# A change to a kernel

A Trainium2 kernel in raw Bass. Each change is traced through the code before it is run; then its result is given, and at the end why.

## The inputs

The reference program's inputs, by name, type and shape:

~~~text
x: float32 [16, 128, 128]
ctx_1024: float32 [16, 128, 128]
L0_xattn_igate_w: float32 [8, 384]
L0_xattn_igate_b: float32 [8]
L0_xattn_fgate_w: float32 [8, 384]
L0_xattn_fgate_b: float32 [8]
L0_xattn_ln_scale: float32 [128]
L0_ffn_k0: bool [256, 512]
L0_ffn_k1: bool [512, 512]
L0_ffn_k2: bool [512, 128]
L0_ffn_s0: float32 []
L0_ffn_s1: float32 []
L0_ffn_s2: float32 []
~~~

## The kernel

This version passes the check below.

~~~python
from contextlib import ExitStack
import concourse.bass as bass
from concourse import mybir
F32 = mybir.dt.float32
F16 = mybir.dt.float16
U8 = mybir.dt.uint8
ALU = mybir.AluOpType
ACT = mybir.ActivationFunctionType
B, S, D = 16, 128, 128
NH = 8
DH = D // NH
GB = 4
NG = B // GB
FG = 2
NF = B // FG
FFN_LAG = 5
SLOTS = B + FFN_LAG + 2
F = 512
FT = F // 128
FU = 2
FB = 3
LAST = 2 * FT // FU
VW = 32
ONE = DH
TOK = FG * S
XR = 3 * GB
LN_EPS = 1e-5
EPS = 1e-6
LOWEST = -3.0e38
DIRECT = 2
NEVER = 1e30
QK_SCALE = 1.0 / DH ** 0.5
X2_SCALE = 2.0 ** 12
W0_SCALE = 2.0 ** -4
W1_SCALE = 2.0 ** -9
OUT_SCALE = 8.0 / (X2_SCALE * W0_SCALE * W1_SCALE)
def ffn_of_slot(n):
    f, r = divmod(n - FFN_LAG, FG)
    early, late = (([(f - 1, 3)], [(f, 0), (f, 1)]), ([(f - 1, LAST)], [(f, 2)]))[r]
    return tuple([(i, m) for i, m in part if 0 <= i < NF] for part in (early, late))
SUMS = [at for n in range(SLOTS) for part in ffn_of_slot(n) for at in part]
HIDDEN_SUMS = [at for at in SUMS if at[1] < LAST]
def sums_to(f, m):
    return SUMS.index((f, m)) + 1
def hidden_to(f, m):
    return HIDDEN_SUMS.index((f, m)) + 1
def xattn_ffn(nc, x, ctx_in, igate_w, igate_b, fgate_w, fgate_b, ln_scale, k0, k1, k2, s0, s1, s2, running_max, out):
    with ExitStack() as stack:
        def sb(name, shape, dt=F32):
            return stack.enter_context(nc.sbuf_tensor(name, shape, dt))
        def ps(name, shape, dt=F32):
            return stack.enter_context(nc.psum_tensor(name, shape, dt))
        def sem(name):
            return stack.enter_context(nc.semaphore(name))
        ident = sb("ident", [128, 128])
        ident16 = sb("ident16", [128, 128], F16)
        gate_rows = sb("gate_rows", [2 * NH, 3 * D])
        wq = sb("wq", [128, 2, VW])
        wkv = sb("wkv", [128, 2, VW])
        bias_in = sb("bias_in", [NH, 2])
        gate_b = sb("gate_b", [128, 2])
        lns = sb("lns", [128, D])
        above = sb("above", [128, S])
        minus_half = sb("minus_half", [128, 1])
        s_in = sb("s_in", [128, 3])
        s_work = sb("s_work", [128, 8])
        k0_in = sb("k0_in", [128, 2, F], U8)
        k1_in = sb("k1_in", [128, FT, F], U8)
        k2_in = sb("k2_in", [128, FT, D], U8)
        w0 = sb("w0", [128, F], F16)
        w1 = sb("w1", [128, FT, F], F16)
        w2 = sb("w2", [128, FT, D], F16)
        xs = sb("xs", [128, B, D])
        cs_in = sb("cs_in", [128, B, D])
        vals = sb("vals", [128, 2, GB, NH, VW])
        xn = sb("xn", [128, 2 * GB, D])
        st_q = sb("st_q", [128, GB, 6])
        mv_q = sb("mv_q", [128, GB, 2])
        ve_q = sb("ve_q", [128, GB])
        rs_q = sb("rs_q", [128, GB])
        qcT = sb("qcT", [128, 2, GB, 2, S])
        q_heads = sb("q_heads", [128, 2, GB, NH, S])
        f_min = sb("f_min", [128, S])
        f_abs = sb("f_abs", [128, S])
        f_exp = sb("f_exp", [128, S])
        f_ln = sb("f_ln", [128, S])
        cumf = sb("cumf", [128, S])
        a_row = sb("a_row", [128, S])
        max_row = sb("max_row", [128, 2, S])
        m_row = sb("m_row", [128, S])
        aT = sb("aT", [128, 2, GB, VW])
        em = sb("em", [128, 2, GB, VW])
        maxb = sb("maxb", [128, 2, GB, NH, S])
        dmat = sb("dmat", [128, 2, NH, S])
        cmat = sb("cmat", [128, 2, NH, S])
        oT = sb("oT", [128, 2, 2, S])
        den = sb("den", [128, 2, NH])
        hatt = sb("hatt", [128, 2, D])
        st_h = sb("st_h", [128, 2, 6])
        mv_h = sb("mv_h", [128, 2, 2])
        ve_h = sb("ve_h", [128, 2])
        rs_h = sb("rs_h", [128, 2])
        hsc = sb("hsc", [128, 2, D])
        x1 = sb("x1", [128, XR, D])
        st_x = sb("st_x", [128, 2, 6])
        mv_x = sb("mv_x", [128, 2, 2])
        ve_x = sb("ve_x", [128, 2])
        rs_x = sb("rs_x", [128, 2])
        x2 = sb("x2", [128, 2, D])
        x2p = sb("x2p", [128, 2, 2, D], F16)
        x2T = sb("x2T", [128, 2, 2, TOK], F16)
        h1 = sb("h1", [128, FT, 2, TOK], F16)
        h2 = sb("h2", [128, FT, 2, TOK], F16)
        outb = sb("outb", [128, 2, FG, D])
        pG = ps("pG", [128, 4, S])
        pS = ps("pS", [128, NH, S])
        pO = ps("pO", [128, 4, S])
        pX = ps("pX", [128, 2, 2, TOK], F16)
        pF = [ps(f"pF{i}", [128, 2, TOK], F32) for i in range(FB)]
        ctx_loaded = [sem(f"ctx_loaded{g}") for g in range(NG)]
        x_loaded = [sem(f"x_loaded{g}") for g in range(NG)]
        gatew_loaded = sem("gatew_loaded")
        ffnw_loaded = sem("ffnw_loaded")
        lns_loaded = sem("lns_loaded")
        consts_ready = sem("consts_ready")
        q_heads_cleared = sem("q_heads_cleared")
        cleared = sem("cleared")
        gatew_turned = sem("gatew_turned")
        gatew_ready = sem("gatew_ready")
        ffnw_ready = sem("ffnw_ready")
        q_stats = sem("q_stats")
        q_rstd = sem("q_rstd")
        xn_ready = sem("xn_ready")
        vals_ready = sem("vals_ready")
        turned = sem("turned")
        turned_out = sem("turned_out")
        gates_ready = sem("gates_ready")
        f_min_ready = sem("f_min_ready")
        f_ln_ready = sem("f_ln_ready")
        max_ready = sem("max_ready")
        m_ready = sem("m_ready")
        am_turned = sem("am_turned")
        am_ready = sem("am_ready")
        max_stored = sem("max_stored")
        max_spread = [[sem(f"max_spread{p}{j}") for j in range(GB)] for p in range(2)]
        heads_spread = [sem(f"heads_spread{p}") for p in range(2)]
        scores_ready = sem("scores_ready")
        exp_ready = sem("exp_ready")
        direct_spread = sem("direct_spread")
        direct_masked = sem("direct_masked")
        masked = sem("masked")
        c_ready = sem("c_ready")
        pv_ready = sem("pv_ready")
        oT_ready = sem("oT_ready")
        o_turned = sem("o_turned")
        o_read = sem("o_read")
        h_stats = sem("h_stats")
        h_centre = sem("h_centre")
        h_rstd = sem("h_rstd")
        x_stats = sem("x_stats")
        x_rstd = sem("x_rstd")
        x1_ready = sem("x1_ready")
        x2_ready = sem("x2_ready")
        x2_high = sem("x2_high")
        x2_low = sem("x2_low")
        x2_turned = sem("x2_turned")
        x2T_ready = sem("x2T_ready")
        ffn_sums = sem("ffn_sums")
        ffn_high = sem("ffn_high")
        ffn_low = sem("ffn_low")
        out_ready = sem("out_ready")
        out_stored = [sem(f"out_stored{p}") for p in range(2)]
        dve_own = sem("dve_own")
        act_own = sem("act_own")
        pool_own = sem("pool_own")
        def group_rows(dram, g):
            return dram[GB * g:GB * (g + 1)].rearrange("b s d -> s b d")
        def ffn_place(f, m):
            return pF[SUMS.index((f, m)) % FB][:, :]
        def hidden(f, m, part):
            tile = FU * m % FT
            return (h1 if m < LAST // 2 else h2)[:, tile:tile + FU, part]
        def store(sp, f):
            sp.wait_ge(out_ready, f + 1)
            sp.dma_start(out[FG * f:FG * (f + 1)].rearrange("b s d -> s b d"),
                         outb[:, f % 2]).then_inc(out_stored[f % 2], 16)
        block = stack.enter_context(nc.Block())
        @block.sync
        def _(sp):
            def load_x(g):
                sp.dma_start(xs[:, GB * g:GB * (g + 1)], group_rows(x, g)).then_inc(x_loaded[g], 16)
            def load_ctx(g):
                sp.dma_start(cs_in[:, GB * g:GB * (g + 1)], group_rows(ctx_in, g)).then_inc(ctx_loaded[g], 16)
            load_x(0)
            for n, bias in enumerate((igate_b, fgate_b)):
                sp.dma_start(bias_in[:, n:n + 1], bias.rearrange("(h a) -> h a", a=1)).then_inc(gatew_loaded, 16)
            load_x(1)
            load_ctx(1)
            for k_dram, k_in in ((k0, k0_in), (k1, k1_in), (k2, k2_in)):
                sp.dma_start(k_in[:, :, :], k_dram.rearrange("(c p) n -> p c n", p=128)).then_inc(ffnw_loaded, 16)
            load_x(2)
            def spread_heads(g):
                sp.wait_ge(q_heads_cleared, g % 2 + 1)
                if g >= 2:
                    sp.wait_ge(scores_ready, 2 * GB * (g - 1))
                sp.wait_ge(turned_out, 2 * (g + 1))
                for h in range(NH):
                    sp.dma_start(q_heads[DH * h:DH * (h + 1), g % 2, :, h],
                                  qcT[DH * h:DH * (h + 1), g % 2, :, 0]).then_inc(heads_spread[g % 2], 16)
            for g in range(NG):
                spread_heads(g)
                p = g % 2
                sp.wait_ge(max_ready, g + 1)
                sp.dma_start(running_max[g], max_row[:, p, :]).then_inc(max_stored, 16)
                sp.wait_ge(max_stored, 16 * (g + 1))
                if g >= 2:
                    sp.wait_ge(exp_ready, GB * (g - 1))
                for j in range(DIRECT if g == 0 else 0, GB):
                    sp.dma_start(maxb[:, p, j],
                                 running_max[g:g + 1, 32 * j:32 * j + NH].broadcast_to([128, NH, S])).then_inc(max_spread[p][j], 16)
                if g == 0:
                    load_ctx(2)
                    load_x(3)
                    load_ctx(3)
            for f in range(NF):
                store(sp, f)
            for p in range(2):
                sp.wait_ge(out_stored[p], 16 * (NF // 2))
        @block.tensor
        def _(pe):
            def turn(g, part):
                if part == 1:
                    pe.wait_ge(ctx_loaded[g], 16)
                    if g >= 1:
                        pe.wait_ge(am_ready, g)
                else:
                    pe.wait_ge(xn_ready, GB * (g + 1))
                    pe.wait_ge(turned_out, 2 * g + 1)
                for n in range(GB * g, GB * (g + 1)):
                    last = pe.transpose(pG[:, n % GB], cs_in[:, n] if part == 1 else xn[:, n % (2 * GB)], ident[:, :])
                last.then_inc(turned, 1)
            def gates(g):
                if g == 0:
                    pe.wait_ge(gatew_ready, 1)
                pe.wait_ge(turned_out, 2 * (g + 1))
                for n in range(2):
                    for part, w in enumerate((wq, wkv)):
                        for j in range(GB):
                            last = pe.matmul(pG[32 * j:32 * j + VW, n], w[:, n, :], qcT[:, g % 2, j, part],
                                             start=(part == 0), stop=(part == 1))
                last.then_inc(gates_ready, 1)
            def turn_am(g):
                pe.wait_ge(m_ready, g + 1)
                pe.transpose(pG[:, 2], a_row[:, :], ident[:, :])
                pe.transpose(pG[:, 3], m_row[:, :], ident[:, :]).then_inc(am_turned, 1)
            def spread_max(n):
                pe.wait_ge(max_ready, 1)
                if n >= 1:
                    pe.wait_ge(direct_masked, n)
                for h in range(NH):
                    last = pe.matmul(pF[h // 4][:, h % 4 // 2, S * (h % 2):S * (h % 2 + 1)],
                                     ident[:, 32 * n + h:32 * n + h + 1].broadcast_to([128, 128]),
                                     max_row[:, 0], start=True, stop=True)
                last.then_inc(direct_spread, 1)
            def scores(n):
                g, j = divmod(n, GB)
                if j == 0:
                    pe.wait_ge(heads_spread[g % 2], 16 * NH * (g // 2 + 1))
                for half in range(2):
                    if n >= 1:
                        pe.wait_ge(c_ready, 2 * (n - 1) + half + 1)
                    pe.matmul(pS[:, 4 * half:4 * half + 4].rearrange("p h s -> p (h s)"), qcT[:, g % 2, j, 1],
                              q_heads[:, g % 2, j, 4 * half:4 * half + 4].rearrange("p h s -> p (h s)"),
                              start=True, stop=True).then_inc(scores_ready, 1)
            def weigh(n):
                pe.wait_ge(vals_ready, n + 1)
                if n >= 1:
                    pe.wait_ge(o_read, n)
                for half in range(2):
                    pe.wait_ge(c_ready, 2 * n + half + 1)
                    for i in range(4):
                        h = 4 * half + i
                        last = pe.matmul(pO[32 * i:32 * i + VW, half], vals[:, n // GB % 2, n % GB, h],
                                         cmat[:, n % 2, h], start=True, stop=True)
                last.then_inc(pv_ready, 1)
            def turn_o(n):
                pe.wait_ge(oT_ready, n + 1)
                for half in range(2):
                    last = pe.transpose(pO[:, 2 + half], oT[:, n % 2, half], ident[:, :])
                last.then_inc(o_turned, 1)
            def turn_x2(n):
                f, j = divmod(n, FG)
                if j == 0 and f >= 2:
                    pe.wait_ge(x2T_ready, f - 1)
                pe.wait_ge(x2_high, n + 1)
                pe.wait_ge(x2_low, n + 1)
                for part in range(2):
                    last = pe.transpose(pX[:, f % 2, part, S * j:S * (j + 1)], x2p[:, n % 2, part], ident16[:, :])
                last.then_inc(x2_turned, 1)
            def ffn(f, m):
                at = SUMS.index((f, m))
                if at >= FB:
                    f_before, m_before = SUMS[at - FB]
                    if m_before == LAST:
                        pe.wait_ge(out_ready, f_before + 1)
                    else:
                        pe.wait_ge(ffn_low, hidden_to(f_before, m_before))
                bank = ffn_place(f, m)
                if m == LAST:
                    pe.wait_ge(ffn_low, hidden_to(f, LAST - 1))
                    for j in range(FG):
                        for k in range(FT):
                            for part in range(2):
                                last = pe.matmul(bank[:, 0, D * j:D * (j + 1)], h2[:, k, part, S * j:S * (j + 1)],
                                                 w2[:, k], start=(k == 0 and part == 0),
                                                 stop=(k == FT - 1 and part == 1))
                    last.then_inc(ffn_sums, 1)
                    return
                for u in range(FU):
                    tile = (FU * m + u) % FT
                    columns = slice(128 * tile, 128 * (tile + 1))
                    if m < LAST // 2:
                        if m == 0:
                            pe.wait_ge(ffnw_ready, 1)
                            pe.wait_ge(x2T_ready, f + 1)
                        for part in range(2):
                            last = pe.matmul(bank[:, u], w0[:, columns], x2T[:, f % 2, part],
                                             start=(part == 0), stop=(part == 1))
                    else:
                        pe.wait_ge(ffn_low, hidden_to(f, LAST // 2 - 1))
                        for k in range(FT):
                            for part in range(2):
                                last = pe.matmul(bank[:, u], w1[:, k, columns], h1[:, k, part],
                                                 start=(k == 0 and part == 0), stop=(k == FT - 1 and part == 1))
                last.then_inc(ffn_sums, 1)
            pe.wait_ge(consts_ready, 1)
            pe.wait_ge(gatew_loaded, 16 * 4)
            for part in range(3):
                last = pe.transpose(pF[0][0:D, 0, 2 * NH * part:2 * NH * (part + 1)], gate_rows[:, D * part:D * (part + 1)],
                                    ident[0:2 * NH, 0:2 * NH])
            for j in range(GB):
                last = pe.matmul(pF[0][32 * j:32 * j + VW, 0, 6 * NH:6 * NH + 2], ident[0:NH, 0:VW], bias_in[:, :], start=True, stop=True)
            last.then_inc(gatew_turned, 1)
            turn(0, 1)
            turn(0, 0)
            gates(0)
            spread_max(0)
            turn_am(0)
            turn(1, 1)
            for n in range(1, DIRECT):
                spread_max(n)
            turn(1, 0)
            for n in range(SLOTS):
                g, k = divmod(n, GB)
                prepare = n < B and g + 1 < NG
                early, late = ffn_of_slot(n)
                if prepare and k == 0 and n > 0:
                    gates(g + 1)
                if n < B:
                    scores(n)
                if n == 0:
                    gates(1)
                if prepare and k == 1:
                    turn_am(g + 1)
                if k == 3 and g + 2 < NG:
                    turn(g + 2, 1)
                if 0 <= n - 1 < B:
                    weigh(n - 1)
                if 0 <= n - 4 < B:
                    turn_x2(n - 4)
                if k == 3 and g + 2 < NG:
                    turn(g + 2, 0)
                for f, m in early:
                    ffn(f, m)
                if 0 <= n - 1 < B:
                    turn_o(n - 1)
                for f, m in late:
                    ffn(f, m)
        @block.scalar
        def _(act):
            own = [0]
            def step(ins):
                own[0] += 1
                ins.then_inc(act_own, 1)
                act.wait_ge(act_own, own[0])
            def turn_out(g, part):
                act.wait_ge(turned, 2 * g + 2 - part)
                if part == 1 and g >= 2:
                    act.wait_ge(scores_ready, 2 * GB * (g - 1))
                act.copy(qcT[:, g % 2, :, part], pG[:, :]).then_inc(turned_out, 1)
            def gate_logs(g):
                act.wait_ge(f_min_ready, g + 1)
                step(act.activation(f_abs[:, :], pG[:, 1], ACT.Abs, bias=gate_b[:, 1:2]))
                step(act.activation(f_exp[:, :], f_abs[:, :], ACT.Exp, scale=-1.0))
                act.activation(f_ln[:, :], f_exp[:, :], ACT.Ln, bias=1.0).then_inc(f_ln_ready, 1)
            def gate_out(g):
                act.wait_ge(am_turned, g + 1)
                if g >= 2:
                    act.wait_ge(o_read, GB * (g - 1))
                act.copy(aT[:, g % 2].rearrange("p j h -> p (j h)"), pG[:, 2])
                e = em[:, g % 2].rearrange("p j h -> p (j h)")
                step(act.activation(e, pG[:, 3], ACT.Exp, scale=-1.0))
                act.activation(e, e, ACT.Copy, bias=EPS).then_inc(am_ready, 1)
            def decay(n, heads):
                if n >= B:
                    return
                g, j = divmod(n, GB)
                if heads[0] == 0:
                    act.wait_ge(am_ready, g + 1)
                    if n < DIRECT:
                        act.wait_ge(direct_masked, n + 1)
                    else:
                        act.wait_ge(masked, n - DIRECT + 1)
                    if n >= 2:
                        act.wait_ge(c_ready, 2 * (n - 1))
                for h in heads:
                    last = act.activation(dmat[:, n % 2, h], maxb[:, g % 2, j, h], ACT.Exp,
                                          bias=aT[:, g % 2, j, h:h + 1], scale=-1.0)
                if heads[-1] == NH - 1:
                    last.then_inc(exp_ready, 1)
            def take_o(n):
                act.wait_ge(pv_ready, n + 1)
                if n >= 2:
                    act.wait_ge(o_turned, n - 1)
                act.copy(oT[:, n % 2], pO[:, 0:2]).then_inc(oT_ready, 1)
            def x2_take_high(n):
                act.wait_ge(x2_ready, n + 1)
                if n >= 2:
                    act.wait_ge(x2_turned, n - 1)
                act.copy(x2p[:, n % 2, 0], x2[:, n % 2]).then_inc(x2_high, 1)
            def high(f, m):
                if m == LAST:
                    return
                act.wait_ge(ffn_sums, sums_to(f, m))
                act.activation(hidden(f, m, 0), ffn_place(f, m), ACT.Relu).then_inc(ffn_high, 1)
            act.preload_act_table_set("natural_log_exp_and_others")
            act.dma_start(cs_in[:, 0:GB], group_rows(ctx_in, 0)).then_inc(ctx_loaded[0], 16)
            act.dma_start(gate_rows[0:NH, :], igate_w).then_inc(gatew_loaded, 16)
            act.dma_start(gate_rows[NH:2 * NH, :], fgate_w).then_inc(gatew_loaded, 16)
            act.dma_start(lns[:, :], ln_scale.rearrange("(a d) -> a d", a=1).broadcast_to([128, D])).then_inc(lns_loaded, 16)
            for i, s in enumerate((s0, s1, s2)):
                act.dma_start(s_in[:, i:i + 1], s.rearrange("(a d) -> a d", a=1).broadcast_to([128, 1])).then_inc(ffnw_loaded, 16)
            act.wait_ge(consts_ready, 1)
            turn_out(0, 1)
            turn_out(0, 0)
            gate_logs(0)
            gate_out(0)
            turn_out(1, 1)
            turn_out(1, 0)
            decay(0, range(NH))
            for n in range(SLOTS):
                g, k = divmod(n, GB)
                prepare = n < B and g + 1 < NG
                for f, m in ffn_of_slot(n - 1)[1]:
                    high(f, m)
                if prepare and k == 0:
                    gate_logs(g + 1)
                if prepare and k == 1:
                    gate_out(g + 1)
                decay(n + 1, range(0, 3))
                if k == 3 and g + 2 < NG:
                    turn_out(g + 2, 1)
                if 0 <= n - 1 < B:
                    take_o(n - 1)
                if k == 3 and g + 2 < NG:
                    turn_out(g + 2, 0)
                for f, m in ffn_of_slot(n)[0]:
                    high(f, m)
                if 0 <= n - 3 < B:
                    x2_take_high(n - 3)
                decay(n + 1, range(3, NH))
        @block.vector
        def _(dve):
            own = [0]
            def mark(ins):
                own[0] += 1
                ins.then_inc(dve_own, 1)
                return own[0]
            def step(ins):
                dve.wait_ge(dve_own, mark(ins))
            def q_statistics(n):
                if n >= B:
                    return None
                if n % GB == 0:
                    dve.wait_ge(x_loaded[n // GB], 16)
                return mark(dve.bn_stats(st_q[:, n % GB], xs[:, n]))
            def q_moments(n, stats):
                if n >= B:
                    return
                dve.wait_ge(dve_own, stats)
                if n >= GB:
                    dve.wait_ge(q_rstd, n - GB + 1)
                dve.bn_aggr(mv_q[:, n % GB], st_q[:, n % GB]).then_inc(q_stats, 1)
            def norm_q(n):
                if n >= B:
                    return
                dve.wait_ge(q_rstd, n + 1)
                dve.wait_ge(q_stats, n + 1)
                if n >= 2 * GB and n % GB == 0:
                    dve.wait_ge(turned, 2 * (n // GB - 1))
                dve.tensor_scalar(xn[:, n % (2 * GB)], xs[:, n], mv_q[:, n % GB, 0:1], rs_q[:, n % GB:n % GB + 1],
                                  ALU.subtract, ALU.mult).then_inc(xn_ready, 1)
            def forget_min(g):
                dve.wait_ge(gates_ready, g + 1)
                dve.tensor_scalar(f_min[:, :], pG[:, 1], gate_b[:, 1:2], 0.0, ALU.add, ALU.min).then_inc(f_min_ready, 1)
            def gate_scans(g):
                dve.wait_ge(f_ln_ready, g + 1)
                dve.wait_ge(f_min_ready, g + 1)
                step(dve.tensor_tensor_scan(cumf[:, :], f_min[:, :], f_ln[:, :], 0.0, ALU.add, ALU.subtract))
                if g >= 1:
                    dve.wait_ge(am_turned, g)
                step(dve.scalar_tensor_tensor(out=a_row[:, :], in0=pG[:, 0], scalar=gate_b[:, 0:1], in1=cumf[:, :],
                                              op0=ALU.add, op1=ALU.subtract))
                if g >= 2:
                    dve.wait_ge(max_stored, 16 * (g - 1))
                dve.tensor_tensor_scan(max_row[:, g % 2], a_row[:, :], a_row[:, :], LOWEST,
                                       ALU.max, ALU.max).then_inc(max_ready, 1)
                dve.wait_ge(max_ready, g + 1)
                dve.tensor_tensor(m_row[:, :], cumf[:, :], max_row[:, g % 2], ALU.add).then_inc(m_ready, 1)
            def direct_mask(n):
                dve.wait_ge(direct_spread, n + 1)
                if n == 0:
                    dve.wait_ge(consts_ready, 1)
                for half in range(2):
                    last = dve.tensor_tensor(maxb[:, 0, n, 4 * half:4 * half + 4],
                                             pF[half][:, :].rearrange("p a (h s) -> p (a h) s", s=S),
                                             above[:, :].unsqueeze(1).broadcast_to([128, 4, S]), ALU.max)
                last.then_inc(direct_masked, 1)
            def make_c(n):
                dve.wait_ge(exp_ready, n + 1)
                if n >= 2:
                    dve.wait_ge(pv_ready, n - 1)
                for half in range(2):
                    part = slice(4 * half, 4 * half + 4)
                    dve.wait_ge(scores_ready, 2 * n + half + 1)
                    dve.scalar_tensor_tensor(out=cmat[:, n % 2, part].rearrange("p h s -> p (h s)"),
                                             in0=pS[:, part].rearrange("p h s -> p (h s)"), scalar=QK_SCALE,
                                             in1=dmat[:, n % 2, part].rearrange("p h s -> p (h s)"),
                                             op0=ALU.mult, op1=ALU.mult).then_inc(c_ready, 1)
            def by_head(n):
                return pO[:, 2:4].rearrange("p a (i v) -> p (a i) v", v=VW)
            def normalizer_1(n):
                dve.wait_ge(o_turned, n + 1)
                dve.wait_ge(am_ready, n // GB + 1)
                return mark(dve.scalar_tensor_tensor(out=den[:, n % 2], in0=by_head(n)[:, :, ONE], scalar=EPS,
                                                     in1=em[:, n // GB % 2, n % GB, 0:NH],
                                                     op0=ALU.subtract, op1=ALU.max, reverse0=True))
            def normalizer_2(n, before):
                dve.wait_ge(dve_own, before)
                return mark(dve.scalar_tensor_tensor(out=den[:, n % 2], in0=by_head(n)[:, :, ONE], scalar=EPS,
                                                     in1=den[:, n % 2], op0=ALU.add, op1=ALU.max))
            def normalizer_3(n, before):
                dve.wait_ge(dve_own, before)
                return mark(dve.reciprocal(den[:, n % 2], den[:, n % 2]))
            def head_out(n, before):
                dve.wait_ge(dve_own, before)
                dve.tensor_tensor(hatt[:, n % 2].rearrange("p (h d) -> p h d", d=DH), by_head(n)[:, :, 0:DH],
                                  den[:, n % 2].unsqueeze(2).broadcast_to([128, NH, DH]), ALU.mult).then_inc(o_read, 1)
            def h_statistics(n):
                dve.wait_ge(o_read, n + 1)
                return mark(dve.bn_stats(st_h[:, n % 2], hatt[:, n % 2]))
            def h_moments(n, before):
                dve.wait_ge(dve_own, before)
                dve.bn_aggr(mv_h[:, n % 2], st_h[:, n % 2]).then_inc(h_stats, 1)
            def h_centred(n):
                if n == 0:
                    dve.wait_ge(lns_loaded, 16)
                dve.wait_ge(h_stats, n + 1)
                dve.scalar_tensor_tensor(out=hsc[:, n % 2], in0=hatt[:, n % 2], scalar=mv_h[:, n % 2, 0:1],
                                         in1=lns[:, :], op0=ALU.subtract, op1=ALU.mult).then_inc(h_centre, 1)
            def residual(n):
                if n >= XR and n % FG == 0:
                    dve.wait_ge(out_ready, (n - XR) // FG + 1)
                dve.wait_ge(h_centre, n + 1)
                dve.wait_ge(h_rstd, n + 1)
                dve.scalar_tensor_tensor(out=x1[:, n % XR], in0=hsc[:, n % 2], scalar=rs_h[:, n % 2:n % 2 + 1],
                                         in1=xs[:, n], op0=ALU.mult, op1=ALU.add).then_inc(x1_ready, 1)
            def x_statistics(n):
                dve.wait_ge(x1_ready, n + 1)
                return mark(dve.bn_stats(st_x[:, n % 2], x1[:, n % XR]))
            def x_moments(n, before):
                dve.wait_ge(dve_own, before)
                dve.bn_aggr(mv_x[:, n % 2], st_x[:, n % 2]).then_inc(x_stats, 1)
            def norm_x(n):
                e = n % 2
                dve.wait_ge(x_rstd, n + 1)
                dve.wait_ge(x_stats, n + 1)
                if n >= 2:
                    dve.wait_ge(x2_low, n - 1)
                dve.tensor_scalar(x2[:, e], x1[:, n % XR], mv_x[:, e, 0:1], rs_x[:, e:e + 1],
                                  ALU.subtract, ALU.mult).then_inc(x2_ready, 1)
            def take_x2T(f):
                dve.wait_ge(x2_turned, FG * (f + 1))
                if f >= 2:
                    dve.wait_ge(ffn_sums, sums_to(f - 2, LAST // 2 - 1))
                dve.tensor_copy(x2T[:, f % 2], pX[:, f % 2]).then_inc(x2T_ready, 1)
            def low(f, m):
                if m == LAST:
                    dve.wait_ge(ffn_sums, sums_to(f, m))
                    if f >= 2:
                        dve.wait_ge(out_stored[f % 2], 16 * (f // 2))
                    dve.scalar_tensor_tensor(out=outb[:, f % 2].rearrange("p j d -> p (j d)"), in0=ffn_place(f, m)[:, 0],
                                             scalar=s_work[:, 7:8],
                                             in1=x1[:, FG * f % XR:FG * f % XR + FG].rearrange("p j d -> p (j d)"),
                                             op0=ALU.mult, op1=ALU.add).then_inc(out_ready, 1)
                    return
                dve.wait_ge(ffn_high, hidden_to(f, m))
                dve.scalar_tensor_tensor(out=hidden(f, m, 1), in0=ffn_place(f, m), scalar=0.0, in1=hidden(f, m, 0),
                                         op0=ALU.max, op1=ALU.subtract).then_inc(ffn_low, 1)
            def ffn_weights():
                dve.wait_ge(ffnw_loaded, 16 * 6)
                step(dve.tensor_scalar(s_work[:, 0:2], s_in[:, 0:2], 0.0, 2.0, ALU.is_ge, ALU.mult))
                step(dve.tensor_scalar(s_work[:, 0:2], s_work[:, 0:2], 1.0, None, ALU.subtract))
                step(dve.tensor_tensor(s_work[:, 2:4], s_work[:, 0:2], s_in[:, 0:2], ALU.mult))
                step(dve.tensor_scalar(s_work[:, 4:5], s_work[:, 0:1], W0_SCALE, None, ALU.mult))
                step(dve.tensor_scalar(s_work[:, 5:6], s_work[:, 1:2], 2.0 * W1_SCALE, None, ALU.mult))
                step(dve.tensor_scalar(s_work[:, 6:7], s_work[:, 1:2], W1_SCALE, None, ALU.mult))
                step(dve.tensor_tensor(s_work[:, 7:8], s_work[:, 2:3], s_work[:, 3:4], ALU.mult))
                step(dve.tensor_tensor(s_work[:, 7:8], s_work[:, 7:8], s_in[:, 2:3], ALU.mult))
                step(dve.tensor_scalar(s_work[:, 7:8], s_work[:, 7:8], OUT_SCALE, None, ALU.mult))
                step(dve.tensor_tensor(w0[:, :], k0_in[:, 0], k0_in[:, 1], ALU.subtract))
                step(dve.tensor_scalar(w0[:, :], w0[:, :], s_work[:, 4:5], None, ALU.mult))
                step(dve.tensor_scalar(w1[:, :, :], k1_in[:, :, :], s_work[:, 5:6], s_work[:, 6:7],
                                       ALU.mult, ALU.subtract))
                dve.tensor_scalar(w2[:, :, :], k2_in[:, :, :], 2.0, 1.0, ALU.mult, ALU.subtract).then_inc(ffnw_ready, 1)
            def gate_cols(part):
                return pF[0][0:D, 0, 2 * NH * part:2 * NH * (part + 1)].rearrange("p (n h) -> p n h", n=2)
            step(dve.memset(wq[:, :, :], 0.0))
            dve.memset(wkv[:, :, :], 0.0).then_inc(cleared, 1)
            dve.wait_ge(cleared, 1)
            def q_group(g):
                at = q_statistics(GB * g)
                for n in range(GB * g, GB * (g + 1)):
                    after = q_statistics(n + 1) if n + 1 < GB * (g + 1) else None
                    q_moments(n, at)
                    at = after
            def norm_group(g):
                for n in range(GB * g, GB * (g + 1)):
                    norm_q(n)
            q_group(0)
            norm_group(0)
            dve.wait_ge(gatew_turned, 1)
            step(dve.tensor_copy(gate_b[:, :], pF[0][:, 0, 6 * NH:6 * NH + 2]))
            step(dve.tensor_copy(wq[:, :, 0:NH], gate_cols(0)))
            step(dve.tensor_copy(wkv[:, :, 0:NH], gate_cols(1)))
            dve.tensor_tensor(wkv[:, :, 0:NH], gate_cols(2), wkv[:, :, 0:NH], ALU.add).then_inc(gatew_ready, 1)
            q_group(1)
            forget_min(0)
            norm_group(1)
            gate_scans(0)
            for n in range(DIRECT):
                direct_mask(n)
            ffn_weights()
            for n in range(2 * GB, 2 * GB + 2):
                q_moments(n, q_statistics(n))
            norm_q(2 * GB)
            for n in range(SLOTS):
                g, k = divmod(n, GB)
                prepare = n < B and g + 1 < NG
                before = ffn_of_slot(n - 1)[1]
                early, late = ffn_of_slot(n)
                behind = 0 <= n - 1 < B
                for f, m in before:
                    low(f, m)
                if prepare and k == 0:
                    forget_min(g + 1)
                if n < B:
                    make_c(n)
                if 0 <= n - 3 < B:
                    norm_x(n - 3)
                if 0 <= n - 2 < B:
                    residual(n - 2)
                q_at = q_statistics(n + 2 * GB + 2)
                if 0 <= n - 2 < B:
                    x_at = x_statistics(n - 2)
                if prepare and k == 0:
                    gate_scans(g + 1)
                if (n - FFN_LAG) % FG == 0 and 0 <= n - FFN_LAG < B:
                    take_x2T((n - FFN_LAG) // FG)
                for f, m in early:
                    low(f, m)
                if behind:
                    at = normalizer_1(n - 1)
                norm_q(n + 2 * GB + 1)
                if behind:
                    at = normalizer_2(n - 1, at)
                q_moments(n + 2 * GB + 2, q_at)
                if 0 <= n - 2 < B:
                    x_moments(n - 2, x_at)
                if behind:
                    at = normalizer_3(n - 1, at)
                    head_out(n - 1, at)
                if behind:
                    at = h_statistics(n - 1)
                if behind:
                    h_moments(n - 1, at)
                if behind:
                    h_centred(n - 1)
        @block.gpsimd
        def _(pool):
            own = [0]
            def step(ins):
                own[0] += 1
                ins.then_inc(pool_own, 1)
                pool.wait_ge(pool_own, own[0])
            def rstd(dst, var, work, scale):
                step(pool.tensor_scalar(work, var, LN_EPS, scale, ALU.add, ALU.mult))
                return pool.tensor_tensor(dst, work, minus_half[:, :], ALU.pow)
            def q_scale(n, count=1):
                if n >= B:
                    return
                e = n % GB
                pool.wait_ge(q_stats, n + count)
                if n >= GB:
                    pool.wait_ge(xn_ready, n + count - GB)
                step(pool.tensor_scalar(ve_q[:, e:e + count], mv_q[:, e:e + count, 1], LN_EPS, None, ALU.add))
                pool.tensor_tensor(rs_q[:, e:e + count], ve_q[:, e:e + count],
                                   minus_half[:, :].broadcast_to([128, count]), ALU.pow).then_inc(q_rstd, count)
            def take_values(n):
                if n >= B:
                    return
                g, j = divmod(n, GB)
                if j == 0:
                    pool.wait_ge(ctx_loaded[g], 16)
                if n >= 2 * GB:
                    pool.wait_ge(pv_ready, n - 2 * GB + 1)
                pool.tensor_copy(vals[:, g % 2, j, :, 0:DH], cs_in[:, n].rearrange("p (h d) -> p h d", d=DH)).then_inc(vals_ready, 1)
            def mask(n):
                if n >= B:
                    return
                g, j = divmod(n, GB)
                direct = g % 2 == 0 and j < DIRECT
                pool.wait_ge(max_spread[g % 2][j], 16 * (g // 2 + (0 if direct else 1)))
                pool.affine_select(out=maxb[:, g % 2, j], in_=maxb[:, g % 2, j], compare_op=ALU.is_ge, fill=NEVER,
                                   base=0, pattern=[[0, NH], [1, S]], channel_multiplier=-1).then_inc(masked, 1)
            def h_scale(n):
                e = n % 2
                pool.wait_ge(h_stats, n + 1)
                if n >= 2:
                    pool.wait_ge(x1_ready, n - 1)
                rstd(rs_h[:, e:e + 1], mv_h[:, e, 1:2], ve_h[:, e:e + 1], 1.0).then_inc(h_rstd, 1)
            def x_scale(n):
                e = n % 2
                pool.wait_ge(x_stats, n + 1)
                if n >= 2:
                    pool.wait_ge(x2_ready, n - 1)
                rstd(rs_x[:, e:e + 1], mv_x[:, e, 1:2], ve_x[:, e:e + 1], X2_SCALE ** -2).then_inc(x_rstd, 1)
            def x2_take_low(n):
                pool.wait_ge(x2_high, n + 1)
                pool.tensor_tensor(x2p[:, n % 2, 1], x2[:, n % 2], x2p[:, n % 2, 0], ALU.subtract).then_inc(x2_low, 1)
            step(pool.memset(minus_half[:, :], -0.5))
            step(pool.memset(ident[:, :], 0.0))
            step(pool.affine_select(out=ident[:, :], in_=ident[:, :], compare_op=ALU.not_equal, fill=1.0, base=0,
                                    pattern=[[-1, 128]], channel_multiplier=1))
            step(pool.tensor_copy(ident16[:, :], ident[:, :]))
            step(pool.memset(above[:, :], NEVER))
            step(pool.affine_select(out=above[:, :], in_=above[:, :], compare_op=ALU.is_gt, fill=LOWEST,
                                    base=0, pattern=[[-1, S]], channel_multiplier=1))
            step(pool.memset(vals[:, :, :, :, DH:VW], 0.0))
            pool.memset(vals[:, :, :, :, ONE:ONE + 1], 1.0).then_inc(consts_ready, 1)
            pool.wait_ge(consts_ready, 1)
            q_scale(0, GB)
            pool.memset(q_heads[:, 0], 0.0).then_inc(q_heads_cleared, 1)
            q_scale(GB, GB)
            pool.memset(q_heads[:, 1], 0.0).then_inc(q_heads_cleared, 1)
            for n in range(GB):
                take_values(n)
            q_scale(2 * GB)
            q_scale(2 * GB + 1)
            for n in range(SLOTS):
                if n % GB != 2:
                    mask(n + 2)
                if 0 <= n - 3 < B:
                    x2_take_low(n - 3)
                if n % GB == 2:
                    mask(n + 2)
                q_scale(n + 2 * GB + 2)
                if 0 <= n - 2 < B:
                    x_scale(n - 2)
                take_values(n + GB)
                if 0 <= n - 1 < B:
                    h_scale(n - 1)
_INS = ['x', 'ctx_1024', 'L0_xattn_igate_w', 'L0_xattn_igate_b', 'L0_xattn_fgate_w', 'L0_xattn_fgate_b',
        'L0_xattn_ln_scale', 'L0_ffn_k0', 'L0_ffn_k1', 'L0_ffn_k2', 'L0_ffn_s0', 'L0_ffn_s1', 'L0_ffn_s2']
def kernel(**inputs):
    import numpy as np
    import concourse.bacc as bacc
    from concourse.bass_utils import run_bass_kernel_spmd
    nc = bacc.Bacc("TRN2", target_bir_lowering=False, num_devices=1)
    arrays, args = {}, []
    for name in _INS:
        a = np.ascontiguousarray(inputs[name])
        arrays[f"in_{name}"] = a
        args.append(nc.dram_tensor(f"in_{name}", a.shape, mybir.dt.from_np(a.dtype), kind="ExternalInput").ap())
    running_max = nc.dram_tensor("running_max", [NG, 128, S], F32, kind="Internal").ap()
    out = nc.dram_tensor("out", [B, S, D], F32, kind="ExternalOutput").ap()
    xattn_ffn(nc, *args, running_max, out)
    result = run_bass_kernel_spmd(nc, [arrays], core_ids=[0])
    return result.results[0]["out"]
~~~

## The check

Each version is built for the chip and then run in the instruction-level simulator with its race detector on. The run must end, and the outputs must be finite and agree with the reference within bounds. A version can fail by a data race, a semaphore race, a deadlock, NaN or inf, wrong values, a read of memory that it has not written, or a refusal by the build. The simulator fills memory that was never written with NaN and refuses most reads of bytes that still belong to an earlier tile.

## Change 1, to the kernel above

~~~diff
--- before.py
+++ after.py
@@ -27,7 +27,7 @@
 LN_EPS = 1e-5
 EPS = 1e-6
 LOWEST = -3.0e38
-DIRECT = 2
+DIRECT = 1
 NEVER = 1e30
 QK_SCALE = 1.0 / DH ** 0.5
 X2_SCALE = 2.0 ** 12
@@ -122,6 +122,7 @@
         gatew_loaded = sem("gatew_loaded")
         ffnw_loaded = sem("ffnw_loaded")
         lns_loaded = sem("lns_loaded")
+        ident_ready = sem("ident_ready")
         consts_ready = sem("consts_ready")
         q_heads_cleared = sem("q_heads_cleared")
         cleared = sem("cleared")
@@ -333,6 +334,11 @@
                                 last = pe.matmul(bank[:, u], w1[:, k, columns], h1[:, k, part],
                                                  start=(k == 0 and part == 0), stop=(k == FT - 1 and part == 1))
                 last.then_inc(ffn_sums, 1)
+            def keep_busy(products):
+                for _ in range(products):
+                    pe.matmul(pS[:, 0], ident[:, :], ident[:, :], start=True, stop=True)
+            pe.wait_ge(ident_ready, 1)
+            keep_busy(0)
             pe.wait_ge(consts_ready, 1)
             pe.wait_ge(gatew_loaded, 16 * 4)
             for part in range(3):
@@ -342,14 +348,20 @@
                 last = pe.matmul(pF[0][32 * j:32 * j + VW, 0, 6 * NH:6 * NH + 2], ident[0:NH, 0:VW], bias_in[:, :], start=True, stop=True)
             last.then_inc(gatew_turned, 1)
             turn(0, 1)
+            keep_busy(0)
             turn(0, 0)
+            keep_busy(0)
             gates(0)
+            keep_busy(0)
             spread_max(0)
             turn_am(0)
+            keep_busy(0)
             turn(1, 1)
             for n in range(1, DIRECT):
                 spread_max(n)
+            keep_busy(0)
             turn(1, 0)
+            keep_busy(0)
             for n in range(SLOTS):
                 g, k = divmod(n, GB)
                 prepare = n < B and g + 1 < NG
@@ -607,7 +619,7 @@
                 dve.wait_ge(ffn_high, hidden_to(f, m))
                 dve.scalar_tensor_tensor(out=hidden(f, m, 1), in0=ffn_place(f, m), scalar=0.0, in1=hidden(f, m, 0),
                                          op0=ALU.max, op1=ALU.subtract).then_inc(ffn_low, 1)
-            def ffn_weights():
+            def ffn_scalars():
                 dve.wait_ge(ffnw_loaded, 16 * 6)
                 step(dve.tensor_scalar(s_work[:, 0:2], s_in[:, 0:2], 0.0, 2.0, ALU.is_ge, ALU.mult))
                 step(dve.tensor_scalar(s_work[:, 0:2], s_work[:, 0:2], 1.0, None, ALU.subtract))
@@ -618,8 +630,10 @@
                 step(dve.tensor_tensor(s_work[:, 7:8], s_work[:, 2:3], s_work[:, 3:4], ALU.mult))
                 step(dve.tensor_tensor(s_work[:, 7:8], s_work[:, 7:8], s_in[:, 2:3], ALU.mult))
                 step(dve.tensor_scalar(s_work[:, 7:8], s_work[:, 7:8], OUT_SCALE, None, ALU.mult))
+            def ffn_weights_0():
                 step(dve.tensor_tensor(w0[:, :], k0_in[:, 0], k0_in[:, 1], ALU.subtract))
                 step(dve.tensor_scalar(w0[:, :], w0[:, :], s_work[:, 4:5], None, ALU.mult))
+            def ffn_weights_1():
                 step(dve.tensor_scalar(w1[:, :, :], k1_in[:, :, :], s_work[:, 5:6], s_work[:, 6:7],
                                        ALU.mult, ALU.subtract))
                 dve.tensor_scalar(w2[:, :, :], k2_in[:, :, :], 2.0, 1.0, ALU.mult, ALU.subtract).then_inc(ffnw_ready, 1)
@@ -648,11 +662,11 @@
             forget_min(0)
             norm_group(1)
             gate_scans(0)
+            for n in range(2 * GB, 2 * GB + 2):
+                q_moments(n, q_statistics(n))
             for n in range(DIRECT):
                 direct_mask(n)
-            ffn_weights()
-            for n in range(2 * GB, 2 * GB + 2):
-                q_moments(n, q_statistics(n))
+            ffn_scalars()
             norm_q(2 * GB)
             for n in range(SLOTS):
                 g, k = divmod(n, GB)
@@ -662,10 +676,12 @@
                 behind = 0 <= n - 1 < B
                 for f, m in before:
                     low(f, m)
-                if prepare and k == 0:
+                if prepare and k == 0 and n > 0:
                     forget_min(g + 1)
                 if n < B:
                     make_c(n)
+                if n == 0:
+                    forget_min(1)
                 if 0 <= n - 3 < B:
                     norm_x(n - 3)
                 if 0 <= n - 2 < B:
@@ -696,6 +712,10 @@
                     h_moments(n - 1, at)
                 if behind:
                     h_centred(n - 1)
+                if n == 0:
+                    ffn_weights_0()
+                if n == 1:
+                    ffn_weights_1()
         @block.gpsimd
         def _(pool):
             own = [0]
@@ -750,8 +770,9 @@
                 pool.tensor_tensor(x2p[:, n % 2, 1], x2[:, n % 2], x2p[:, n % 2, 0], ALU.subtract).then_inc(x2_low, 1)
             step(pool.memset(minus_half[:, :], -0.5))
             step(pool.memset(ident[:, :], 0.0))
-            step(pool.affine_select(out=ident[:, :], in_=ident[:, :], compare_op=ALU.not_equal, fill=1.0, base=0,
-                                    pattern=[[-1, 128]], channel_multiplier=1))
+            pool.affine_select(out=ident[:, :], in_=ident[:, :], compare_op=ALU.not_equal, fill=1.0, base=0,
+                               pattern=[[-1, 128]], channel_multiplier=1).then_inc(ident_ready, 1)
+            pool.wait_ge(ident_ready, 1)
             step(pool.tensor_copy(ident16[:, :], ident[:, :]))
             step(pool.memset(above[:, :], NEVER))
             step(pool.affine_select(out=above[:, :], in_=above[:, :], compare_op=ALU.is_gt, fill=LOWEST,
@@ -765,6 +786,8 @@
             pool.memset(q_heads[:, 1], 0.0).then_inc(q_heads_cleared, 1)
             for n in range(GB):
                 take_values(n)
+            for n in range(DIRECT, 2):
+                mask(n)
             q_scale(2 * GB)
             q_scale(2 * GB + 1)
             for n in range(SLOTS):
~~~

### Trace

1. Hunks in order.
 - `DIRECT` goes from 2 to 1. It governs the SP range for g = 0, `decay`, `mask`, and the `spread_max` and `direct_mask` counts.
 - A new semaphore `ident_ready` is added.
 - PE gains `keep_busy(products)` into `pS[:, 0]`, a wait on `ident_ready`, and seven `keep_busy(0)` calls.
 - `ffn_weights` splits into `ffn_scalars`, `ffn_weights_0` and `ffn_weights_1`.
 - On DVE the moments of 8 and 9 move before `direct_mask`.
 - `forget_min(1)` moves behind `make_c(0)`.
 - The weight conversions move to the ends of slots 0 and 1.
 - Pool signals `ident_ready` from the identity's `affine_select`.
 - Pool runs `mask(n)` for n in `range(DIRECT, 2)` before `q_scale(8)`.

2. `for _ in range(products)` with 0 emits no matmul, so `pS` gains no writer and `scores(0)` keeps its bank to itself. The only new PE instruction is `pe.wait_ge(ident_ready, 1)`. Its one increment comes from Pool's third instruction, which needs no other engine. Pool then waits on it before `tensor_copy(ident16, ident)`, which replaces the wait that `step` supplied. The removed `step` also leaves `own[0]` one lower, in step with `pool_own`. PE still waits for `consts_ready` before its first transpose. About 72 semaphores are named, against the 256 on the core, of which some are reserved.

3. `DIRECT = 1`: who fills `maxb[:, 0, 1]`? Formerly `direct_mask(1)` did. Now SP runs `range(1, 4)` for g = 0, so a DMA writes j = 1, with `max_spread[0][1]` reaching 16. `mask(1)` has g = 0, j = 1, `direct` false, and waits for 16*(0+1) = 16, the full count of that DMA. `affine_select` then fills the positions where s is less than the partition with `NEVER`. That is the same triangle that `above` gives by max. The bytes are written, masked and signalled.

4. Does the `masked` count match? Pool's order is mask(1), then mask(2) in slot 0, mask(3) in slot 1, and so on. `decay(1)` waits for `masked >= 1`, `decay(2)` for 2, and `decay(15)` for 15. The total is 15 masks, for n = 1..15. `decay(0)` waits for `direct_masked >= 1`, raised by the one remaining `direct_mask(0)`. All meet exactly.

5. The second use of parity 0 (g = 2): j = 0 has `direct` true, so `mask(8)` waits for 16*(1+0) = 16, and its g = 0 DMA was indeed skipped. j = 1 waits for 32, with 16 from each of g = 0 and g = 2. Could the g = 2 increment satisfy the wait in `mask(1)`? SP issues g = 2 only after `exp_ready >= 4`, which needs `decay(1)`, which needs `mask(1)` finished. The same wait protects `maxb[:, 0, 0..3]` from being overwritten before the exps read it.

6. Can Pool block for ever in `mask(1)`, now ahead of `q_scale(8)`? It needs the SP chain: `spread_heads(0)` (`q_heads_cleared >= 1`, `turned_out >= 2`), `max_ready >= 1`, then `max_stored >= 16`.
 - `q_heads_cleared` comes from earlier Pool work.
 - `turned_out` 2 needs `xn_ready >= 4`, which needs `q_scale(0, 4)`, earlier on Pool.
 - `max_ready` comes from `gate_scans(0)`. DVE ahead of it needs `q_rstd >= 8`, which `q_scale(4, 4)`, also earlier on Pool, provides.
 - DVE first needs `q_scale(8)` at `norm_q(8)`, after `gate_scans(0)`.
 The chain has no arrow back into Pool.

7. Moved moments: `q_statistics(8)` waits for `x_loaded[2]`, issued early on SP. `q_moments(8)` waits for `q_rstd >= 5`, and n = 9 for `>= 6`; both are met once `q_scale(4, 4)` added 4 to reach 8. That wait also orders Pool's reads of `mv_q[:, 0]` and `mv_q[:, 1]` before the overwrite. The DVE readers `norm_q(4)` and `norm_q(5)` precede on the strict FIFO, with the waited scans between. `q_scale(8)` wants `q_stats >= 9` and `xn_ready >= 5`. No value went missing here.

8. PSUM of the direct spread: `spread_max(0)` writes `pF[0]` and `pF[1]` after `max_ready`, so after DVE's gate-column reads. `range(1, 1)` is empty, so no second spread. Who separates `direct_mask(0)` from `ffn(0, 0)` in `pF[0]`? PE waits for `x2T_ready >= 1`, posted by DVE much later in its queue; `ffn(0, 1)` in `pF[1]` follows on PE. `max_row[:, 0]` is rewritten in `gate_scans(2)` after DVE has already waited for `direct_spread` 1 and for `max_stored` 16.

9. `forget_min(1)` after `make_c(0)`: does this make a cycle? `make_c(0)` needs `exp_ready >= 1` from `decay(0)`, which ACT runs before its slot loop, and the scores of n = 0, which PE issues before `gates(1)` anyway. `decay(0)` needs `am_ready >= 1` and `direct_masked >= 1`, both from work already behind DVE. ACT's `gate_logs(1)` waits for `f_min_ready >= 2`, then gets it. `gate_scans(1)` still follows in slot 0. For n = 4 and 8 the old place remains, and `n > 0` prevents a second call at n = 0. So `f_min_ready` totals 4.

10. `pG` is one bank. DVE's read in `forget_min(1)` follows `gates_ready >= 2`; ACT's Abs follows `f_min_ready`; DVE's `a_row` read follows `f_ln_ready`; PE's next write, `turn_am(1)`, follows `m_ready >= 2`. The move changes when, not in what order, these engines enter the bank.

11. FFN weights: `ffn_scalars` ends in a `step`, so `s_work[:, 4:8]` is complete. Slot 0 writes `w0` in two waited steps; slot 1 writes `w1` with a waited step, then `w2` carries `ffnw_ready`. The first consumer is `ffn(0, 0)` in slot 5 (`divmod(0, 2)` = (0, 0), late part), which waits for `ffnw_ready >= 1`. Could PE be stuck there with DVE still in slot 1? DVE's slots 0 and 1 need only PE work of slots 0 and 1. The first `low(0, 0)` comes in slot 6. Later `ffn` calls follow on PE.

12. Marks inside the slots: `q_at` and `x_at` are waited within their own slot, before the added steps, and `own[0]` counts every one. `step` waits for the running total, so neither new place leaves a skewed number.

13. Forecast: no fault found. The riskiest new access is the exp of `decay(1)` on `maxb[:, 0, 1]`, now filled by DMA and masked by Pool; `act.wait_ge(masked, n - DIRECT + 1)` with the added early `mask(1)` closes it. The version should end with the same values.

Verdict before the run: it passes the check (chance of passing: 94 in 100).

### Result

The version passed the check.

## Why change 1 passed

A near version produced NaN or inf:

~~~text
NonfiniteError: dt.float32@maxb_set+1152:[[8192, 128], [1, 128]]_acted has 11 nonfinite elements, 0.067138671875%
~~~

From that version to this one:

~~~diff
--- before.py
+++ after.py
@@ -339,5 +339,5 @@
                     pe.matmul(pS[:, 0], ident[:, :], ident[:, :], start=True, stop=True)
             pe.wait_ge(ident_ready, 1)
-            keep_busy(14)
+            keep_busy(0)
             pe.wait_ge(consts_ready, 1)
             pe.wait_ge(gatew_loaded, 16 * 4)
@@ -349,18 +349,18 @@
             last.then_inc(gatew_turned, 1)
             turn(0, 1)
-            keep_busy(4)
+            keep_busy(0)
             turn(0, 0)
-            keep_busy(3)
+            keep_busy(0)
             gates(0)
-            keep_busy(12)
+            keep_busy(0)
             spread_max(0)
             turn_am(0)
-            keep_busy(8)
+            keep_busy(0)
             turn(1, 1)
             for n in range(1, DIRECT):
                 spread_max(n)
-            keep_busy(8)
+            keep_busy(0)
             turn(1, 0)
-            keep_busy(10)
+            keep_busy(0)
             for n in range(SLOTS):
                 g, k = divmod(n, GB)
@@ -787,4 +787,6 @@
             for n in range(GB):
                 take_values(n)
+            for n in range(DIRECT, 2):
+                mask(n)
             q_scale(2 * GB)
             q_scale(2 * GB + 1)
~~~

The weakest place is block 1. With `DIRECT = 1`, `direct_mask(1)` is gone, so SP's `range(DIRECT if g == 0 else 0, GB)` fills `maxb[:, 0, 1]` by DMA and Pool must mask it. The slot loop begins at `mask(n + 2)`, that is `mask(2)`; the added `for n in range(DIRECT, 2): mask(n)` supplies block 1. It waits for `max_spread[0][1]` at 16 and raises `masked` to 1. `decay(1)` waits for `masked >= 1 - 1 + 1 = 1`, so increment k now stands for block k.

The near version lacks those two lines. There `mask(2)` gave the first increment and let `decay(1)` read a block that nobody had masked. The message fits: offset 1152 = 1*8*128 + 128 is parity 0, j = 1, h = 1, and 11 nonfinite elements of 128*128 are 0.0671 %. Likely those are positions with s below the partition, where the unmasked exponent can be positive and large enough that `Exp` overflows; `NEVER` turns them into zero. So few of them suggest that the DMA had landed.

The near version would also post only 14 increments, against the 15 that `decay(15)` asks for (not run). The rule comes from the code: a counted wait that guards a block must be met only once the block's own producer has finished. With `DIRECT = 2`, `direct_mask(1)` covered block 1.

On a chip. No chip run of this version is shown, and a pass in the simulator leaves that open.

The trace in hindsight. The forecast was right. Steps 3 and 4 decided it: they found the new filler and masker of `maxb[:, 0, 1]` and counted 15 masks, for n = 1..15, against `masked >= 15` at `decay(15)`. Both recount exactly. Step 6, that `mask(1)` placed before `q_scale(8)` closes no cycle, and step 9, on the later `forget_min(1)`, are borne out by a run that ended. Nothing rested on left-out lines.

To carry over. When a constant moves a block from one producer path to another, check that the new path's loop really begins at that block, and that the counted wait's n-th increment belongs to the n-th block read.
